# A change to a kernel

A Trainium2 kernel in raw Bass. Each change is traced through the code before it is run; then its result is given, and at the end why.

## The kernel

This version passes the check below.

~~~python
from contextlib import ExitStack
import numpy as np
import concourse.bass as bass
from concourse import mybir
ALU = mybir.AluOpType
ACT = mybir.ActivationFunctionType
F32 = mybir.dt.float32
F32R = mybir.dt.float32r
U32 = mybir.dt.uint32
I32 = mybir.dt.int32
P = 128
F = 32
D = 64
O = 128
H = O // 2
TB = 8
N = TB * D
G = 4
R = P // G
FF = 2 * F
C1 = F // G
LAG = 2
UNROLL = 4
FIRST = LAG + 2
GROUPS = [("exact", [0]), ("pool", [1, 2]), ("vec", [3]), ("pool", [4, 5]), ("vec", [6]), ("pool", [7])]
GN = len(GROUPS)
POOL_SLOTS = [j for kind, slots in GROUPS if kind == "pool" for j in slots]
VEC_SLOTS = [j for kind, slots in GROUPS if kind == "vec" for j in slots]
POOL_GROUPS = [n for n in range(GN) if GROUPS[n][0] == "pool"]
NE = sum(kind == "exact" for kind, _ in GROUPS)
GROUPS_OF_HALF = [sum(slots[0] < C1 // 2 for _, slots in GROUPS), GN]
NP, NV, NG = len(POOL_SLOTS), len(VEC_SLOTS), len(POOL_GROUPS)
def dlrm_tower(nc, dense, ids, offsets, table, Wt1, bt1, Wt2, bt2, Wt3, W0, b0, W1, b1, eye, out):
    B, ND = dense.shape
    TILES = B // TB
    STEPS = TILES + LAG
    BG = B // P
    M1, M2 = Wt1.shape[1], Wt2.shape[1]
    K1, K2 = M1 // P, M2 // P
    GJ = TB * F // P
    LAST = FIRST + (STEPS - 2 * FIRST) // UNROLL * UNROLL
    x_dram = nc.dram_tensor("x_dram", (TILES, FF, N), F32)
    def rows(base, row, step_r, step_g, count):
        return bass.AP(x_dram, base + row * N, [[step_r * N, R], [step_g * N, G], [1, count * N]])
    with ExitStack() as ctx:
        def sb(name, shape, dt=F32):
            return ctx.enter_context(nc.sbuf_tensor(name, shape, dt))
        def pb(name, shape):
            return ctx.enter_context(nc.psum_tensor(name, shape, F32))
        def sem(name):
            return ctx.enter_context(nc.semaphore(name))
        idx = sb("idx", [P, TILES * GJ], I32)
        off = sb("off", [P, 1], I32)
        idx_now = sb("idx_now", [P, UNROLL, GJ], I32)
        emb = sb("emb", [P, UNROLL, GJ, D])
        ident = sb("ident", [P, P])
        w0x = sb("w0x", [P, 4, P])
        w04 = sb("w04", [P, 2, P], F32R)
        w1x = sb("w1x", [P, NE, 2, P])
        w1_hi = sb("w1_hi", [P, C1, 2, P], F32R)
        w1_lo = sb("w1_lo", [P, C1, 2, P], F32R)
        ws = sb("ws", [P, F // 2])
        ws_hi = sb("ws_hi", [P, F // 2], F32R)
        b0_sb = sb("b0_sb", [P, 1])
        b1_sb = sb("b1_sb", [P, 1])
        x4 = sb("x4", [P, 2, N])
        s0 = sb("s0", [P, 2, 4, N])
        x4p = sb("x4p", [P, N])
        z4p = sb("z4p", [P, N])
        s1 = sb("s1", [P, 2, C1, N])
        hid = sb("hid", [H, N])
        hid4 = sb("hid4", [P, 2, 2, N])
        z0 = sb("z0", [P, 2, 2, N])
        z04 = sb("z04", [P, N], F32R)
        z1x = sb("z1x", [P, NE, 2, N])
        z1 = sb("z1", [P, NP, 2, N])
        z1_hi = sb("z1_hi", [P, C1, 2, N], F32R)
        z1_lo = sb("z1_lo", [P, C1, 2, N], F32R)
        junk = sb("junk", [P, 2, TB, D])
        z_flat = z1[:, :, :, :].rearrange("p a k n -> p (a k n)")
        w0 = z_flat[:, 0:F * F]
        w1 = z_flat[:, F * F:F * F + H * F]
        at = F * F + H * F
        w0_flat = z_flat[:, at:at + 16 * F]
        w0s = w0_flat.rearrange("p (i s) -> p s i", s=16)
        w04_flat = z_flat[:, at + 16 * F:at + 24 * F]
        w04s = w04_flat.rearrange("p (v h a i w) -> p v h a i w", v=2, h=2, a=2, w=2)
        h1 = z_flat[:, 0:K1 * B].rearrange("p (k b) -> p k b", k=K1)
        h2 = z_flat[:, K1 * B:(K1 + K2) * B].rearrange("p (k b) -> p k b", k=K2)
        dense_sb = sb("dense_sb", [P, BG, ND])
        zA = sb("zA", [P, B])
        zB = sb("zB", [P, B])
        wtA = sb("wtA", [P, M1])
        wtB = sb("wtB", [P, M1])
        wt2 = sb("wt2", [P, K1, M2])
        wt3 = sb("wt3", [P, K2])
        bt1_sb = sb("bt1_sb", [P, K1])
        bt2_sb = sb("bt2_sb", [P, K2])
        y = sb("y", [1, B])
        out0 = pb("out0", [P, N])
        out1 = pb("out1", [P, 2, N])
        f0 = pb("f0", [P, N])
        f1 = pb("f1", [P, 2, N])
        zv = pb("zv", [P, 2, N])
        wbanks = [out1[:, 0, :], out1[:, 1, :], f1[:, 0, :], f1[:, 1, :]]
        mlp1 = [out0[:, :], f0[:, :], zv[:, 0, :], zv[:, 1, :]]
        mlp2 = [f1[:, 0, :], f1[:, 1, :]]
        mlp3 = out1[0:1, 0, :]
        def w_of(j):
            return wbanks[j // 2][:, j % 2 * 2 * P:(j % 2 + 1) * 2 * P]
        idx_in = sem("idx_in")
        idx_ready = sem("idx_ready")
        idx_copied = sem("idx_copied")
        gathered = [sem(f"gathered{k}") for k in range(UNROLL)]
        stored = [sem(f"stored{k}") for k in range(UNROLL)]
        x4_in = [sem(f"x4_in{k}") for k in range(2)]
        s0_in = [[sem(f"s0_in{k}{h}") for h in range(2)] for k in range(2)]
        pair_in = sem("pair_in")
        s1_in = [[sem(f"s1_in{k}{h}") for h in range(2)] for k in range(2)]
        hid4_in = [sem(f"hid4_in{k}") for k in range(2)]
        w_in = sem("w_in")
        c_in = sem("c_in")
        b_in = sem("b_in")
        m_in = sem("m_in")
        zeroed = sem("zeroed")
        w0s_done = sem("w0s_done")
        ws_done = sem("ws_done")
        transposed = sem("transposed")
        w_hi_done = sem("w_hi_done")
        w_lo_done = sem("w_lo_done")
        dense_t_done = sem("dense_t_done")
        dense_done = sem("dense_done")
        f0_done = sem("f0_done")
        f1_done = sem("f1_done")
        mult0_done = sem("mult0_done")
        f4_done = sem("f4_done")
        mult4_done = sem("mult4_done")
        mult1_done = sem("mult1_done")
        hi0_done = sem("hi0_done")
        hi_pool_done = sem("hi_pool_done")
        hi_vec_done = sem("hi_vec_done")
        hi_first_done = sem("hi_first_done")
        lo0_done = sem("lo0_done")
        lo_pool_done = sem("lo_pool_done")
        lo_vec_done = sem("lo_vec_done")
        lo_first_done = sem("lo_first_done")
        prod0_done = sem("prod0_done")
        prod1_done = sem("prod1_done")
        hid_done = sem("hid_done")
        sum0_done = sem("sum0_done")
        sum1_done = sem("sum1_done")
        m1_done = sem("m1_done")
        h1_done = sem("h1_done")
        m2_done = sem("m2_done")
        h2_done = sem("h2_done")
        m3_done = sem("m3_done")
        y_done = sem("y_done")
        y_out = sem("y_out")
        def steps(eng, body):
            for i in range(FIRST):
                body(i, i)
            with eng.Fori(0, (LAST - FIRST) // UNROLL) as turn:
                for r in range(UNROLL):
                    body(turn * UNROLL + (FIRST + r), FIRST + UNROLL + r)
            for i in range(LAST, STEPS):
                body(i, i)
        def landed(t, model, ring, each):
            return (t - (model % ring - ring)) * (each // ring)
        GATHERS, STORES, X4S, S0S, S1S, HIDS = 16 * GJ, 16, 16, 16, 16, 32
        block = ctx.enter_context(nc.Block())
        @block.sync
        def _(sp):
            sp.dma_start(idx[:, :], ids).then_inc(idx_in, 16)
            sp.dma_start(w0, W0).then_inc(w_in, 16)
            sp.dma_start(ident[:, :], eye).then_inc(c_in, 16)
            sp.dma_start(w1, W1).then_inc(c_in, 16)
            def now(x):
                if not isinstance(x, int):
                    sp.compute_val(x)
                return x
            def base_of(t):
                now(t * (FF * N) * 4)
                return t * (FF * N)
            def store(t, model):
                buf = model % UNROLL
                base, got = base_of(t), now(landed(t, model, UNROLL, GATHERS))
                src = emb[:, buf, :, :].rearrange("p j d -> p (j d)")
                dst = bass.AP(x_dram, base, [[N, F], [GJ * D, G], [F * N, 2], [1, GJ * D]])
                sp.wait_ge(gathered[buf], got)
                sp.dma_start(dst, src.unsqueeze(1).broadcast_to([P, 2, GJ * D])).then_inc(stored[buf], 16)
            def load0(t, model):
                buf = model % 2
                base, kept = base_of(t), now(landed(t, model, UNROLL, STORES))
                copied, used = now(t - 1), now(2 * (t - 1))
                src_x4 = rows(base, 0, 1, 0, 1)
                src_s = [rows(base, 2 * k, 1, 4, 2) for k in range(2)]
                sp.wait_ge(stored[model % UNROLL], kept)
                if model >= 2:
                    sp.wait_ge(f0_done, copied)
                    sp.wait_ge(mult0_done, used)
                sp.dma_start(x4[:, buf, :], src_x4).then_inc(x4_in[buf], 16)
                for k in range(2):
                    sp.dma_start(s0[:, buf, 2 * k:2 * k + 2, :].rearrange("p k n -> p (k n)"), src_s[k]).then_inc(s0_in[buf][k], 16)
            def load_pair(t, model):
                base = base_of(t)
                kept, used = [now(landed(t + a, model + a, UNROLL, STORES)) for a in range(2)], now(t)
                for a in range(2):
                    sp.wait_ge(stored[(model + a) % UNROLL], kept[a])
                if model >= 2:
                    sp.wait_ge(mult4_done, used)
                for part in range(2):
                    for a in range(2):
                        p = part * H + a * R
                        for dst, row in ((x4p, 0), (z4p, F // 2)):
                            src = bass.AP(x_dram, base + (a * FF + row) * N, [[N, F // 2], [0, 2], [1, N]])
                            sp.dma_start(dst[p:p + R, :], src).then_inc(pair_in, 16)
            def load1(t, model):
                buf, n = model % 2, C1 // 2
                base, used = base_of(t), [now(GN * (t - 2) + g) for g in GROUPS_OF_HALF]
                for half in range(2):
                    src = rows(base, half * n, 0, C1, n)
                    if model >= 2:
                        sp.wait_ge(mult1_done, used[half])
                    sp.dma_start(s1[:, buf, half * n:(half + 1) * n, :].rearrange("p c n -> p (c n)"), src).then_inc(s1_in[buf][half], 16)
            def copies(t, model):
                read, made = now(t - 1), now(t + 1)
                if model >= 2:
                    sp.wait_ge(f1_done, read)
                sp.wait_ge(hid_done, made)
                for half in range(2):
                    sp.dma_start(hid4[:, model % 2, half, :],
                                 hid[half * R:(half + 1) * R, :].unsqueeze(1).broadcast_to([R, G, N])).then_inc(hid4_in[model % 2], 16)
            store(0, 0)
            store(1, 1)
            load0(0, 0)
            load_pair(0, 0)
            store(2, 2)
            def body(i, model):
                if model == 0:
                    load0(1, 1)
                    return
                if model + 2 < TILES:
                    store(i + 2, model + 2)
                if model + 1 < TILES:
                    load0(i + 1, model + 1)
                if 0 <= model + 1 - LAG < TILES:
                    load1(i + (1 - LAG), model + 1 - LAG)
                if 0 <= model - 1 < TILES:
                    copies(i - 1, model - 1)
                if model % 2 == 1 and model + 1 < TILES:
                    load_pair(i + 1, model + 1)
                if model == TILES:
                    sp.wait_ge(zeroed, 2)
                    sp.dma_start(wtA[0:ND, :], Wt1[3 * H:3 * H + ND, :]).then_inc(m_in, 16)
                    sp.dma_start(wtA[H:P, :], Wt1[0:H, :]).then_inc(m_in, 16)
                    sp.dma_start(wtB[:, :], Wt1[H:3 * H, :]).then_inc(m_in, 16)
                    sp.dma_start(wt2[:, :, :], Wt2.rearrange("(k p) n -> p k n", p=P)).then_inc(m_in, 16)
                    sp.dma_start(wt3[:, :], Wt3.rearrange("(k p) n -> p (k n)", p=P), allow_slow_non_contiguous=True).then_inc(m_in, 16)
                    sp.dma_start(bt1_sb[:, :], bt1.rearrange("(k p) -> p k", p=P), allow_slow_non_contiguous=True).then_inc(m_in, 16)
                    sp.dma_start(bt2_sb[:, :], bt2.rearrange("(k p) -> p k", p=P), allow_slow_non_contiguous=True).then_inc(m_in, 16)
            steps(sp, body)
            sp.wait_ge(y_done, 1)
            sp.dma_start(out.rearrange("(a b) n -> a (b n)", a=1), y[:, :]).then_inc(y_out, 16)
            sp.wait_ge(y_out, 16)
        @block.gpsimd
        def _(pool):
            nc.gpsimd.memset(wtA[:, :], 0.0).then_inc(zeroed, 1)
            nc.gpsimd.memset(zA[:, :], 0.0).then_inc(zeroed, 1)
            pool.wait_ge(idx_ready, 1)
            def gather(indices, buf, j):
                pool.indirect_dma_start(
                    emb[:, buf, j, :], None, table,
                    bass.IndirectOffsetOnAxis(ap=indices.bitcast(U32), axis=0),
                ).then_inc(gathered[buf], 16)
            for t in range(UNROLL):
                for j in range(GJ):
                    gather(idx[:, t * GJ + j:t * GJ + j + 1], t, j)
            def body(i, model):
                if model + UNROLL < TILES:
                    buf = model % UNROLL
                    pool.wait_ge(stored[buf], landed(i, model, UNROLL, STORES))
                    nc.gpsimd.tensor_copy(idx_now[:, buf, :], idx[:, bass.ds((i + UNROLL) * GJ, GJ)]).then_inc(idx_copied, 1)
                    pool.wait_ge(idx_copied, i + 1)
                def low(k):
                    s = POOL_SLOTS[k]
                    g = [n for n in range(NG) if POOL_SLOTS[k] in GROUPS[POOL_GROUPS[n]][1]][0]
                    pool.wait_ge(hi_pool_done, NG * (i - LAG) + g + 1)
                    nc.gpsimd.tensor_tensor(z1_lo[:, s, :, :], z1[:, k, :, :], z1_hi[:, s, :, :].bitcast(F32),
                                            ALU.subtract).then_inc(lo_pool_done, 1)
                if model >= LAG:
                    low(0)
                    low(1)
                if model + UNROLL < TILES:
                    for j in range(GJ):
                        gather(idx_now[:, buf, j:j + 1], buf, j)
                if model >= LAG:
                    for k in range(2, NP):
                        low(k)
            steps(pool, body)
        @block.scalar
        def _(act):
            act.dma_start(off[:, :], offsets).then_inc(idx_in, 16)
            act.dma_start(b0_sb[:, :], b0.rearrange("(o a) -> o a", a=1)).then_inc(b_in, 16)
            act.dma_start(b1_sb[:, :], b1.rearrange("(o a) -> o a", a=1)).then_inc(b_in, 16)
            act.dma_start(dense_sb[:, :, :], dense.rearrange("(g p) n -> p g n", p=P)).then_inc(b_in, 16)
            def fixed0(t, model):
                act.wait_ge(x4_in[model % 2], landed(t, model, 2, X4S))
                if model > 0:
                    act.wait_ge(mult0_done, 2 * t)
                if model % 2 == 1:
                    act.wait_ge(lo0_done, t + 1)
                nc.scalar.activation(f0[:, :], x4[:, model % 2, :], ACT.Copy).then_inc(f0_done, 1)
            def fixed4(t):
                act.wait_ge(pair_in, 64 * (t + 2))
                act.wait_ge(mult0_done, 2 * t + 2)
                nc.scalar.activation(f0[:, :], x4p[:, :], ACT.Copy).then_inc(f4_done, 2)
            act.wait_ge(transposed, 1)
            nc.scalar.activation(w0x[:, :, :], f1[:, 0, :].rearrange("p (c n) -> p c n", n=P), ACT.Copy).then_inc(w_hi_done, 1)
            act.wait_ge(transposed, 2)
            nc.scalar.activation(w04[:, :, :], f1[:, 1, 0:2 * P].rearrange("p (a n) -> p a n", a=2), ACT.Copy).then_inc(w_hi_done, 1)
            fixed0(0, 0)
            for j in range(C1):
                act.wait_ge(transposed, 3 + j // 2)
                src = w_of(j).rearrange("p (c n) -> p c n", n=P)
                if j < NE:
                    nc.scalar.activation(w1x[:, j, :, :], src, ACT.Copy).then_inc(w_hi_done, 1)
                nc.scalar.activation(w1_hi[:, j, :, :], src, ACT.Copy).then_inc(w_hi_done, 1)
            act.wait_ge(b_in, 16 * 3)
            def fixed1(t, model):
                act.wait_ge(hid4_in[model % 2], landed(t, model, 2, HIDS))
                if model > 0:
                    act.wait_ge(mult1_done, GN * t)
                nc.scalar.activation(f1[:, :, :], hid4[:, model % 2, :, :], ACT.Copy).then_inc(f1_done, 1)
            def hidden(t, model):
                act.wait_ge(prod0_done, 3 * t + 3)
                if model >= 1:
                    act.wait_ge(hid4_in[(model - 1) % 2], landed(t - 1, model - 1, 2, HIDS))
                nc.scalar.activation(hid[:, :], out0[0:H, :], ACT.Relu, bias=b0_sb[0:H, :]).then_inc(hid_done, 1)
            def sums0(t):
                for r in range(TB):
                    done = nc.scalar.activation(junk[H:P, 0, r, :], out0[H:P, r * D:(r + 1) * D], ACT.Relu,
                                                bias=b0_sb[H:P, :], accum_out=zA[H:P, bass.ds(t * TB + r, 1)])
                done.then_inc(sum0_done, 1)
            def sums1(t, model):
                act.wait_ge(prod1_done, C1 * t + C1)
                for r in range(TB):
                    done = nc.scalar.activation(junk[:, 1, r, :], out1[:, model % 2, r * D:(r + 1) * D], ACT.Relu,
                                                bias=b1_sb[:, :], accum_out=zB[:, bass.ds(t * TB + r, 1)])
                done.then_inc(sum1_done, 1)
            def high(t, model, g):
                kind, slots = GROUPS[g]
                a, n = slots[0], len(slots)
                act.wait_ge(mult1_done, GN * t + g + 1)
                if model > 0:
                    act.wait_ge(prod1_done, C1 * (t - 1) + slots[-1] + 1)
                if kind == "pool":
                    k = POOL_SLOTS.index(slots[0])
                    nc.scalar.activation(z1_hi[:, a:a + n, :, :], z1[:, k:k + n, :, :], ACT.Copy).then_inc(hi_pool_done, 1)
                else:
                    nc.scalar.activation(z1_hi[:, a, :, :], zv[:, :, :], ACT.Copy).then_inc(hi_vec_done, 1)
            def high_first(t, model):
                act.wait_ge(mult1_done, GN * t + 1)
                if model > 1:
                    act.wait_ge(prod1_done, C1 * (t - 2) + 1)
                nc.scalar.activation(z1_hi[:, 0, :, :], zv[:, :, :], ACT.Copy).then_inc(hi_first_done, 2)
            def body(i, model):
                t, mt = i - LAG, model - LAG
                pair = model % 2 == 0
                if mt >= 0:
                    fixed1(t, mt)
                if model < TILES and pair:
                    fixed4(i)
                if 1 <= model <= TILES:
                    hidden(i - 1, model - 1)
                if pair:
                    if 1 <= model <= TILES:
                        sums0(i - 1)
                    if model < TILES:
                        act.wait_ge(mult4_done, i + 2)
                        if model > 0:
                            act.wait_ge(prod0_done, 3 * i)
                        nc.scalar.activation(z04[:, :], f0[:, :], ACT.Copy).then_inc(hi0_done, 2)
                if mt >= 1:
                    high(t - 1, mt - 1, 5)
                if not pair:
                    if mt >= 0:
                        high_first(t, mt)
                    if 1 <= model <= TILES:
                        sums0(i - 1)
                if mt >= 0:
                    high(t, mt, 1)
                    high(t, mt, 2)
                if mt >= 2 and pair:
                    sums1(t - 2, mt - 2)
                if model + 1 < TILES:
                    fixed0(i + 1, model + 1)
                if mt >= 2 and not pair:
                    sums1(t - 2, mt - 2)
                if mt >= 0:
                    high(t, mt, 3)
                    high(t, mt, 4)
            steps(act, body)
            high(TILES - 1, TILES - 1, 5)
            for t in (TILES - 2, TILES - 1):
                act.wait_ge(sum1_done, t)
                sums1(t, t)
            act.wait_ge(m_in, 16 * 7)
            for k in range(K1):
                act.wait_ge(m1_done, k + 1)
                nc.scalar.activation(h1[:, k, :], mlp1[k], ACT.Relu, bias=bt1_sb[:, k:k + 1]).then_inc(h1_done, 1)
            for k in range(K2):
                act.wait_ge(m2_done, k + 1)
                nc.scalar.activation(h2[:, k, :], mlp2[k], ACT.Relu, bias=bt2_sb[:, k:k + 1]).then_inc(h2_done, 1)
            act.wait_ge(m3_done, 1)
            nc.scalar.activation(y[:, :], mlp3, ACT.Copy).then_inc(y_done, 1)
        @block.vector
        def _(dve):
            dve.wait_ge(idx_in, 32)
            nc.vector.tensor_tensor(idx[:, :], idx[:, :], off[:, 0:1].broadcast_to([P, TILES * GJ]), ALU.add).then_inc(idx_ready, 1)
            dve.wait_ge(w_in, 16)
            step = F + 1
            def run(at, n):
                return w0[:, at:at + step * (n - 1) + 1:step]
            nc.vector.tensor_tensor(ws[:, :], run(F // 2, F // 2), run(F * (F // 2), F // 2), ALU.add).then_inc(ws_done, 1)
            nc.vector.memset(w04_flat, 0.0).then_inc(ws_done, 1)
            nc.vector.tensor_copy(w0s[:, 0, :], run(0, F))
            for s in range(1, F // 2):
                nc.vector.tensor_tensor(w0s[:, s, 0:F - s], run(s, F - s), run(F * s, F - s), ALU.add)
                last = nc.vector.tensor_tensor(w0s[:, s, F - s:F], run(F * (F - s), s), run(F - s, s), ALU.add)
            last.then_inc(w0s_done, 1)
            dve.wait_ge(ws_done, 2)
            nc.vector.tensor_copy(ws_hi[:, :], ws[:, :]).then_inc(ws_done, 1)
            dve.wait_ge(ws_done, 3)
            for v in range(2):
                for h in range(2):
                    nc.vector.tensor_copy(w04s[:, v, h, v, :, 0], ws_hi[:, :].bitcast(F32))
                    last = nc.vector.tensor_tensor(w04s[:, v, h, v, :, 1], ws[:, :], ws_hi[:, :].bitcast(F32), ALU.subtract)
            last.then_inc(w0s_done, 1)
            def weights_low():
                for j in range(C1):
                    dve.wait_ge(w_hi_done, 2 + NE + j // 2 * 2 + 2)
                    src = w_of(j).rearrange("p (c n) -> p c n", n=P)
                    nc.vector.tensor_tensor(w1_lo[:, j, :, :], src, w1_hi[:, j, :, :].bitcast(F32),
                                            ALU.subtract).then_inc(w_lo_done, 1)
                dve.wait_ge(dense_t_done, 1)
                dve.wait_ge(zeroed, 2)
                nc.vector.tensor_copy(zA[0:ND, :], zv[0:ND, 1, :]).then_inc(dense_done, 1)
            def low(t, v):
                dve.wait_ge(hi_vec_done, NV * t + v + 1)
                a = VEC_SLOTS[v]
                nc.vector.tensor_tensor(z1_lo[:, a, :, :], zv[:, :, :], z1_hi[:, a, :, :].bitcast(F32),
                                        ALU.subtract).then_inc(lo_vec_done, 1)
            def low_first(t):
                dve.wait_ge(hi_first_done, t + 1)
                nc.vector.tensor_tensor(z1_lo[:, 0, :, :], zv[:, :, :], z1_hi[:, 0, :, :].bitcast(F32),
                                        ALU.subtract).then_inc(lo_first_done, 2)
            def mult1(t, mt, g):
                kind, slots = GROUPS[g]
                j, n = slots[0], len(slots)
                if kind == "exact" and mt % 2 == 1:
                    dve.wait_ge(lo_vec_done, NV * t)
                    dst = zv[:, :, :].unsqueeze(1)
                elif kind == "exact":
                    dst = z1x[:, j:j + 1, :, :]
                    if mt > 0:
                        dve.wait_ge(prod1_done, C1 * (t - 1) + j + 1)
                elif kind == "pool":
                    k = POOL_SLOTS.index(j)
                    dst = z1[:, k:k + n, :, :]
                    if mt > 0:
                        dve.wait_ge(lo_pool_done, NP * (t - 1) + k + n)
                else:
                    dst = zv[:, :, :].unsqueeze(1)
                nc.vector.tensor_tensor(dst, s1[:, mt % 2, j:j + n, :].unsqueeze(2).broadcast_to([P, n, 2, N]),
                                        f1[:, :, :].unsqueeze(1).broadcast_to([P, n, 2, N]), ALU.mult).then_inc(mult1_done, 1)
            def body(i, model):
                t, mt = i - LAG, model - LAG
                buf = model % 2
                first_of_pair = model < TILES and model % 2 == 0
                if model < TILES:
                    dve.wait_ge(f0_done, i + 1)
                    for k in range(2):
                        dve.wait_ge(s0_in[buf][k], landed(i, model, 2, S0S))
                        if model > 0:
                            dve.wait_ge(prod0_done, 3 * (i - 1) + k + 1)
                        nc.vector.tensor_tensor(z0[:, k, :, :], s0[:, buf, 2 * k:2 * k + 2, :],
                                                f0[:, :].unsqueeze(1).broadcast_to([P, 2, N]), ALU.mult).then_inc(mult0_done, 1)
                if model == 0:
                    weights_low()
                if mt >= 1:
                    low(t - 1, 1)
                def mult4():
                    dve.wait_ge(f4_done, i + 2)
                    nc.vector.tensor_tensor(f0[:, :], z4p[:, :], f0[:, :], ALU.mult).then_inc(mult4_done, 2)
                def low0():
                    dve.wait_ge(hi0_done, i + 2)
                    nc.vector.tensor_tensor(z04[H:P, :], f0[H:P, :], z04[H:P, :].bitcast(F32), ALU.subtract).then_inc(lo0_done, 2)
                if mt < 0:
                    if first_of_pair:
                        mult4()
                        low0()
                    return
                dve.wait_ge(f1_done, t + 1)
                dve.wait_ge(s1_in[mt % 2][0], landed(t, mt, 2, S1S))
                mult1(t, mt, 0)
                if first_of_pair:
                    mult4()
                mult1(t, mt, 1)
                if first_of_pair:
                    low0()
                if mt % 2 == 1:
                    low_first(t)
                    dve.wait_ge(lo_first_done, t + 1)
                elif mt > 0:
                    dve.wait_ge(lo_vec_done, NV * t)
                mult1(t, mt, 2)
                dve.wait_ge(s1_in[mt % 2][1], landed(t, mt, 2, S1S))
                mult1(t, mt, 3)
                low(t, 0)
                dve.wait_ge(lo_vec_done, NV * t + 1)
                mult1(t, mt, 4)
                mult1(t, mt, 5)
            steps(dve, body)
            low(TILES - 1, 1)
        @block.tensor
        def _(pe):
            pe.wait_ge(c_in, 32)
            pe.wait_ge(w0s_done, 1)
            for k in range(4):
                last = nc.tensor.transpose(f1[:, 0, k * P:(k + 1) * P], w0_flat[:, k::4], ident[:, :])
            last.then_inc(transposed, 1)
            pe.wait_ge(w0s_done, 2)
            for a in range(2):
                last = nc.tensor.transpose(f1[:, 1, a * P:(a + 1) * P], w04_flat[:, a * P:(a + 1) * P], ident[:, :])
            last.then_inc(transposed, 1)
            for n in range(C1 // 2):
                if n >= 2:
                    pe.wait_ge(w_hi_done, n - 1)
                for j in (2 * n, 2 * n + 1):
                    for half in range(2):
                        last = nc.tensor.transpose(w_of(j)[:, half * P:(half + 1) * P],
                                                   w1[:, half * R * F + j:(half + 1) * R * F:C1], ident[:, :])
                last.then_inc(transposed, 1)
            pe.wait_ge(b_in, 16 * 3)
            for g in range(BG):
                last = nc.tensor.transpose(zv[0:ND, 1, g * P:(g + 1) * P], dense_sb[:, g, :], ident[:, :])
            last.then_inc(dense_t_done, 1)
            def pairs0(i, model):
                if model == 0:
                    pe.wait_ge(w_hi_done, 2)
                if model > 0:
                    pe.wait_ge(hid_done, i)
                    pe.wait_ge(sum0_done, i)
                for k in range(2):
                    pe.wait_ge(mult0_done, 2 * i + k + 1)
                    for h in range(2):
                        last = nc.tensor.matmul(out0[:, :], w0x[:, 2 * k + h, :], z0[:, k, h, :],
                                                start=(k == 0 and h == 0), stop=False)
                    last.then_inc(prod0_done, 1)
            def rest0(i, model):
                pe.wait_ge(lo0_done, i + 2 - model % 2)
                nc.tensor.matmul(out0[:, :], w04[:, model % 2, :], z04[:, :], start=False, stop=True).then_inc(prod0_done, 1)
            def split(t, model, j, stop):
                for h in range(2):
                    passes = [(w1_hi, z1_hi), (w1_lo, z1_hi), (w1_hi, z1_lo)]
                    for n, (w, z) in enumerate(passes):
                        last = nc.tensor.matmul(out1[:, model % 2, :], w[:, j, h, :], z[:, j, h, :],
                                                start=(j == 0 and h == 0 and n == 0), stop=(stop and h == 1 and n == 2))
                last.then_inc(prod1_done, 1)
            def first1(t, model):
                if model == 0:
                    pe.wait_ge(w_hi_done, 2 + C1 + NE)
                    pe.wait_ge(w_lo_done, C1)
                if model > 1:
                    pe.wait_ge(sum1_done, t - 1)
                if model % 2 == 1:
                    pe.wait_ge(lo_first_done, t + 1)
                    split(t, model, 0, False)
                    return
                for j in range(NE):
                    pe.wait_ge(mult1_done, GN * t + j + 1)
                    for h in range(2):
                        last = nc.tensor.matmul(out1[:, model % 2, :], w1x[:, j, h, :], z1x[:, j, h, :],
                                                start=(j == 0 and h == 0), stop=False)
                    last.then_inc(prod1_done, 1)
            def top_of_zA():
                pe.wait_ge(m_in, 16 * 7)
                pe.wait_ge(sum0_done, TILES)
                for k in range(K1):
                    nc.tensor.matmul(mlp1[k], wtA[:, k * P:(k + 1) * P], zA[:, :], start=True, stop=False)
            def split1(t, model):
                for j in range(NE, C1):
                    if j in VEC_SLOTS:
                        pe.wait_ge(lo_vec_done, NV * t + VEC_SLOTS.index(j) + 1)
                    else:
                        pe.wait_ge(lo_pool_done, NP * t + POOL_SLOTS.index(j) + 1)
                    split(t, model, j, j == C1 - 1)
            def body(i, model):
                if model < TILES:
                    pairs0(i, model)
                if model >= LAG:
                    first1(i - LAG, model - LAG)
                if model < TILES:
                    rest0(i, model)
                if model >= LAG:
                    split1(i - LAG, model - LAG)
            steps(pe, body)
            top_of_zA()
            pe.wait_ge(sum1_done, TILES)
            for k in range(K1):
                nc.tensor.matmul(mlp1[k], wtB[:, k * P:(k + 1) * P], zB[:, :], start=False, stop=True).then_inc(m1_done, 1)
            for j in range(K2):
                for k in range(K1):
                    pe.wait_ge(h1_done, k + 1)
                    last = nc.tensor.matmul(mlp2[j], wt2[:, k, j * P:(j + 1) * P], h1[:, k, :], start=(k == 0), stop=(k == K1 - 1))
                last.then_inc(m2_done, 1)
            for k in range(K2):
                pe.wait_ge(h2_done, k + 1)
                last = nc.tensor.matmul(mlp3, wt3[:, k:k + 1], h2[:, k, :], start=(k == 0), stop=(k == K2 - 1))
            last.then_inc(m3_done, 1)
_WEIGHTS = ["W_top1", "b_top1", "W_top2", "b_top2", "W_top3", "L0_rec_W0", "L0_rec_b0", "L0_rec_W1", "L0_rec_b1"]
def kernel(**inputs):
    import numpy as _np
    import concourse.bacc as _bacc
    from concourse import mybir as _mybir
    from concourse.bass_utils import run_bass_kernel_spmd as _run
    nc = _bacc.Bacc("TRN2", target_bir_lowering=False, num_devices=1)
    arrays = {}
    def give(name, a):
        arrays[f"in_{name}"] = a
        return nc.dram_tensor(f"in_{name}", a.shape, _mybir.dt.from_np(a.dtype), kind="ExternalInput").ap()
    tables = [inputs[f"tbl_{f}"] for f in range(F)]
    starts = _np.cumsum([0] + [t.shape[0] for t in tables])[:F].astype(_np.int32)
    assert sum(t.shape[0] for t in tables) < 2 ** 24
    dense = give("dense_ctx", _np.ascontiguousarray(inputs["dense_ctx"]))
    lists = _np.asarray(inputs["ids"]).reshape(-1, G, TB // G, F).transpose(3, 1, 0, 2)
    ids = give("ids", _np.ascontiguousarray(lists.reshape(P, -1)))
    offsets = give("offsets", _np.ascontiguousarray(_np.repeat(starts, G)[:, None]))
    table = give("tables", _np.concatenate(tables, axis=0))
    weights = [give(name, _np.ascontiguousarray(inputs[name])) for name in _WEIGHTS]
    eye = give("eye", _np.eye(P, dtype=_np.float32))
    out = nc.dram_tensor("out", (inputs["ids"].shape[0], 1), _mybir.dt.float32, kind="ExternalOutput").ap()
    dlrm_tower(nc, dense, ids, offsets, table, *weights, eye, out)
    r = _run(nc, [arrays], core_ids=[0])
    return r.results[0]["out"]
~~~

## The check

Each version is built for the chip and then run in the instruction-level simulator with its race detector on. The run must end, and the outputs must be finite and agree with the reference within bounds. A version can fail by a data race, a semaphore race, a deadlock, NaN or inf, wrong values, a read of memory that it has not written, or a refusal by the build. The simulator fills memory that was never written with NaN and refuses most reads of bytes that still belong to an earlier tile.

## Change 1, to the kernel above

~~~diff
--- before.py
+++ after.py
@@ -59,7 +59,9 @@
         w1x = sb("w1x", [P, NE, 2, P])
         w1_hi = sb("w1_hi", [P, C1, 2, P], F32R)
         w1_lo = sb("w1_lo", [P, C1, 2, P], F32R)
+        sel = sb("sel", [H, 2, P])
         ws = sb("ws", [P, F // 2])
+        w0n = sb("w0n", [H, P])
         ws_hi = sb("ws_hi", [P, F // 2], F32R)
         b0_sb = sb("b0_sb", [P, 1])
         b1_sb = sb("b1_sb", [P, 1])
@@ -84,7 +86,9 @@
         w0_flat = z_flat[:, at:at + 16 * F]
         w0s = w0_flat.rearrange("p (i s) -> p s i", s=16)
         w04_flat = z_flat[:, at + 16 * F:at + 24 * F]
+        w0n_flat = z_flat[:, at + 24 * F:at + 26 * F]
         w04s = w04_flat.rearrange("p (v h a i w) -> p v h a i w", v=2, h=2, a=2, w=2)
+        xn = z1x[0:H, 0, :, :]
         h1 = z_flat[:, 0:K1 * B].rearrange("p (k b) -> p k b", k=K1)
         h2 = z_flat[:, K1 * B:(K1 + K2) * B].rearrange("p (k b) -> p k b", k=K2)
         dense_sb = sb("dense_sb", [P, BG, ND])
@@ -115,6 +119,7 @@
         stored = [sem(f"stored{k}") for k in range(UNROLL)]
         x4_in = [sem(f"x4_in{k}") for k in range(2)]
         s0_in = [[sem(f"s0_in{k}{h}") for h in range(2)] for k in range(2)]
+        xn_in = [sem(f"xn_in{k}") for k in range(2)]
         pair_in = sem("pair_in")
         s1_in = [[sem(f"s1_in{k}{h}") for h in range(2)] for k in range(2)]
         hid4_in = [sem(f"hid4_in{k}") for k in range(2)]
@@ -123,6 +128,7 @@
         b_in = sem("b_in")
         m_in = sem("m_in")
         zeroed = sem("zeroed")
+        xn_zero = sem("xn_zero")
         w0s_done = sem("w0s_done")
         ws_done = sem("ws_done")
         transposed = sem("transposed")
@@ -130,9 +136,11 @@
         w_lo_done = sem("w_lo_done")
         dense_t_done = sem("dense_t_done")
         dense_done = sem("dense_done")
+        sel_done = sem("sel_done")
         f0_done = sem("f0_done")
         f1_done = sem("f1_done")
         mult0_done = sem("mult0_done")
+        multn_done = sem("multn_done")
         f4_done = sem("f4_done")
         mult4_done = sem("mult4_done")
         mult1_done = sem("mult1_done")
@@ -166,6 +174,8 @@
                 body(i, i)
         def landed(t, model, ring, each):
             return (t - (model % ring - ring)) * (each // ring)
+        def spread(t, model):
+            return landed(t, model, 2, HIDS) - (HIDS if model % 2 == 0 else 0)
         GATHERS, STORES, X4S, S0S, S1S, HIDS = 16 * GJ, 16, 16, 16, 16, 32
         block = ctx.enter_context(nc.Block())
         @block.sync
@@ -201,12 +211,17 @@
                 sp.dma_start(x4[:, buf, :], src_x4).then_inc(x4_in[buf], 16)
                 for k in range(2):
                     sp.dma_start(s0[:, buf, 2 * k:2 * k + 2, :].rearrange("p k n -> p (k n)"), src_s[k]).then_inc(s0_in[buf][k], 16)
+            def load_rest(t):
+                src = bass.AP(x_dram, (t * FF + F // 2) * N, [[N, F // 2], [1, N]])
+                sp.wait_ge(stored[t], STORES)
+                sp.wait_ge(xn_zero, 1)
+                sp.dma_start(xn[G - 1:H:G, t, :], src).then_inc(xn_in[t], 16)
             def load_pair(t, model):
                 base = base_of(t)
-                kept, used = [now(landed(t + a, model + a, UNROLL, STORES)) for a in range(2)], now(t)
+                kept, used = [now(landed(t + a, model + a, UNROLL, STORES)) for a in range(2)], now(t - 2)
                 for a in range(2):
                     sp.wait_ge(stored[(model + a) % UNROLL], kept[a])
-                if model >= 2:
+                if model >= 4:
                     sp.wait_ge(mult4_done, used)
                 for part in range(2):
                     for a in range(2):
@@ -233,11 +248,12 @@
             store(0, 0)
             store(1, 1)
             load0(0, 0)
-            load_pair(0, 0)
+            load_rest(0)
             store(2, 2)
             def body(i, model):
                 if model == 0:
                     load0(1, 1)
+                    load_rest(1)
                     return
                 if model + 2 < TILES:
                     store(i + 2, model + 2)
@@ -245,7 +261,7 @@
                     load0(i + 1, model + 1)
                 if 0 <= model + 1 - LAG < TILES:
                     load1(i + (1 - LAG), model + 1 - LAG)
-                if 0 <= model - 1 < TILES:
+                if 1 <= model - 1 < TILES:
                     copies(i - 1, model - 1)
                 if model % 2 == 1 and model + 1 < TILES:
                     load_pair(i + 1, model + 1)
@@ -264,6 +280,7 @@
             sp.wait_ge(y_out, 16)
         @block.gpsimd
         def _(pool):
+            nc.gpsimd.memset(xn[:, :, :], 0.0).then_inc(xn_zero, 1)
             nc.gpsimd.memset(wtA[:, :], 0.0).then_inc(zeroed, 1)
             nc.gpsimd.memset(zA[:, :], 0.0).then_inc(zeroed, 1)
             pool.wait_ge(idx_ready, 1)
@@ -307,17 +324,20 @@
                 act.wait_ge(x4_in[model % 2], landed(t, model, 2, X4S))
                 if model > 0:
                     act.wait_ge(mult0_done, 2 * t)
-                if model % 2 == 1:
-                    act.wait_ge(lo0_done, t + 1)
+                if 1 <= model <= 2:
+                    act.wait_ge(multn_done, t)
+                elif model % 2 == 1:
+                    act.wait_ge(lo0_done, t - 1)
                 nc.scalar.activation(f0[:, :], x4[:, model % 2, :], ACT.Copy).then_inc(f0_done, 1)
             def fixed4(t):
-                act.wait_ge(pair_in, 64 * (t + 2))
+                act.wait_ge(pair_in, 64 * t)
                 act.wait_ge(mult0_done, 2 * t + 2)
                 nc.scalar.activation(f0[:, :], x4p[:, :], ACT.Copy).then_inc(f4_done, 2)
             act.wait_ge(transposed, 1)
             nc.scalar.activation(w0x[:, :, :], f1[:, 0, :].rearrange("p (c n) -> p c n", n=P), ACT.Copy).then_inc(w_hi_done, 1)
             act.wait_ge(transposed, 2)
-            nc.scalar.activation(w04[:, :, :], f1[:, 1, 0:2 * P].rearrange("p (a n) -> p a n", a=2), ACT.Copy).then_inc(w_hi_done, 1)
+            nc.scalar.activation(w04[:, :, :], f1[:, 1, 0:2 * P].rearrange("p (a n) -> p a n", a=2), ACT.Copy)
+            nc.scalar.activation(w0n[:, :], f1[0:H, 1, 2 * P:3 * P], ACT.Copy).then_inc(w_hi_done, 1)
             fixed0(0, 0)
             for j in range(C1):
                 act.wait_ge(transposed, 3 + j // 2)
@@ -326,15 +346,17 @@
                     nc.scalar.activation(w1x[:, j, :, :], src, ACT.Copy).then_inc(w_hi_done, 1)
                 nc.scalar.activation(w1_hi[:, j, :, :], src, ACT.Copy).then_inc(w_hi_done, 1)
             act.wait_ge(b_in, 16 * 3)
+            act.wait_ge(zeroed, 2)
             def fixed1(t, model):
-                act.wait_ge(hid4_in[model % 2], landed(t, model, 2, HIDS))
-                if model > 0:
-                    act.wait_ge(mult1_done, GN * t)
+                act.wait_ge(hid4_in[model % 2], spread(t, model))
+                act.wait_ge(mult1_done, GN * t)
                 nc.scalar.activation(f1[:, :, :], hid4[:, model % 2, :, :], ACT.Copy).then_inc(f1_done, 1)
             def hidden(t, model):
                 act.wait_ge(prod0_done, 3 * t + 3)
-                if model >= 1:
-                    act.wait_ge(hid4_in[(model - 1) % 2], landed(t - 1, model - 1, 2, HIDS))
+                if model == 1:
+                    act.wait_ge(f1_done, 1)
+                elif model > 1:
+                    act.wait_ge(hid4_in[(model - 1) % 2], spread(t - 1, model - 1))
                 nc.scalar.activation(hid[:, :], out0[0:H, :], ACT.Relu, bias=b0_sb[0:H, :]).then_inc(hid_done, 1)
             def sums0(t):
                 for r in range(TB):
@@ -366,18 +388,18 @@
             def body(i, model):
                 t, mt = i - LAG, model - LAG
                 pair = model % 2 == 0
-                if mt >= 0:
+                if mt >= 1:
                     fixed1(t, mt)
-                if model < TILES and pair:
+                if LAG <= model < TILES and pair:
                     fixed4(i)
                 if 1 <= model <= TILES:
                     hidden(i - 1, model - 1)
                 if pair:
                     if 1 <= model <= TILES:
                         sums0(i - 1)
-                    if model < TILES:
-                        act.wait_ge(mult4_done, i + 2)
-                        if model > 0:
+                    if LAG <= model < TILES:
+                        act.wait_ge(mult4_done, i)
+                        if model > LAG:
                             act.wait_ge(prod0_done, 3 * i)
                         nc.scalar.activation(z04[:, :], f0[:, :], ACT.Copy).then_inc(hi0_done, 2)
                 if mt >= 1:
@@ -422,7 +444,7 @@
             def run(at, n):
                 return w0[:, at:at + step * (n - 1) + 1:step]
             nc.vector.tensor_tensor(ws[:, :], run(F // 2, F // 2), run(F * (F // 2), F // 2), ALU.add).then_inc(ws_done, 1)
-            nc.vector.memset(w04_flat, 0.0).then_inc(ws_done, 1)
+            nc.vector.memset(z_flat[:, at + 16 * F:at + 26 * F], 0.0).then_inc(ws_done, 1)
             nc.vector.tensor_copy(w0s[:, 0, :], run(0, F))
             for s in range(1, F // 2):
                 nc.vector.tensor_tensor(w0s[:, s, 0:F - s], run(s, F - s), run(F * s, F - s), ALU.add)
@@ -430,12 +452,16 @@
             last.then_inc(w0s_done, 1)
             dve.wait_ge(ws_done, 2)
             nc.vector.tensor_copy(ws_hi[:, :], ws[:, :]).then_inc(ws_done, 1)
+            nc.vector.tensor_copy(w0n_flat[:, G - 1::G], ws[:, :])
             dve.wait_ge(ws_done, 3)
             for v in range(2):
                 for h in range(2):
                     nc.vector.tensor_copy(w04s[:, v, h, v, :, 0], ws_hi[:, :].bitcast(F32))
                     last = nc.vector.tensor_tensor(w04s[:, v, h, v, :, 1], ws[:, :], ws_hi[:, :].bitcast(F32), ALU.subtract)
             last.then_inc(w0s_done, 1)
+            dve.wait_ge(c_in, 32)
+            nc.vector.tensor_copy(sel[:, :, :].rearrange("p h (r g) -> p (h r) g", g=G),
+                                  ident[0:H, 0:H].unsqueeze(2).broadcast_to([H, H, G])).then_inc(sel_done, 1)
             def weights_low():
                 for j in range(C1):
                     dve.wait_ge(w_hi_done, 2 + NE + j // 2 * 2 + 2)
@@ -462,7 +488,9 @@
                     dst = zv[:, :, :].unsqueeze(1)
                 elif kind == "exact":
                     dst = z1x[:, j:j + 1, :, :]
-                    if mt > 0:
+                    if mt == 0:
+                        dve.wait_ge(prod0_done, 6)
+                    else:
                         dve.wait_ge(prod1_done, C1 * (t - 1) + j + 1)
                 elif kind == "pool":
                     k = POOL_SLOTS.index(j)
@@ -476,7 +504,7 @@
             def body(i, model):
                 t, mt = i - LAG, model - LAG
                 buf = model % 2
-                first_of_pair = model < TILES and model % 2 == 0
+                first_of_pair = LAG <= model < TILES and model % 2 == 0
                 if model < TILES:
                     dve.wait_ge(f0_done, i + 1)
                     for k in range(2):
@@ -485,20 +513,20 @@
                             dve.wait_ge(prod0_done, 3 * (i - 1) + k + 1)
                         nc.vector.tensor_tensor(z0[:, k, :, :], s0[:, buf, 2 * k:2 * k + 2, :],
                                                 f0[:, :].unsqueeze(1).broadcast_to([P, 2, N]), ALU.mult).then_inc(mult0_done, 1)
+                if model < 2:
+                    dve.wait_ge(xn_in[model], 16)
+                    nc.vector.tensor_tensor(xn[:, model, :], xn[:, model, :], f0[0:H, :], ALU.mult).then_inc(multn_done, 1)
                 if model == 0:
                     weights_low()
                 if mt >= 1:
                     low(t - 1, 1)
                 def mult4():
-                    dve.wait_ge(f4_done, i + 2)
+                    dve.wait_ge(f4_done, i)
                     nc.vector.tensor_tensor(f0[:, :], z4p[:, :], f0[:, :], ALU.mult).then_inc(mult4_done, 2)
                 def low0():
-                    dve.wait_ge(hi0_done, i + 2)
+                    dve.wait_ge(hi0_done, i)
                     nc.vector.tensor_tensor(z04[H:P, :], f0[H:P, :], z04[H:P, :].bitcast(F32), ALU.subtract).then_inc(lo0_done, 2)
                 if mt < 0:
-                    if first_of_pair:
-                        mult4()
-                        low0()
                     return
                 dve.wait_ge(f1_done, t + 1)
                 dve.wait_ge(s1_in[mt % 2][0], landed(t, mt, 2, S1S))
@@ -531,7 +559,8 @@
             last.then_inc(transposed, 1)
             pe.wait_ge(w0s_done, 2)
             for a in range(2):
-                last = nc.tensor.transpose(f1[:, 1, a * P:(a + 1) * P], w04_flat[:, a * P:(a + 1) * P], ident[:, :])
+                nc.tensor.transpose(f1[:, 1, a * P:(a + 1) * P], w04_flat[:, a * P:(a + 1) * P], ident[:, :])
+            last = nc.tensor.transpose(f1[0:H, 1, 2 * P:3 * P], w0n_flat, ident[:, :])
             last.then_inc(transposed, 1)
             for n in range(C1 // 2):
                 if n >= 2:
@@ -558,7 +587,11 @@
                                                 start=(k == 0 and h == 0), stop=False)
                     last.then_inc(prod0_done, 1)
             def rest0(i, model):
-                pe.wait_ge(lo0_done, i + 2 - model % 2)
+                if model < 2:
+                    pe.wait_ge(multn_done, model + 1)
+                    nc.tensor.matmul(out0[:, :], w0n[:, :], xn[:, model, :], start=False, stop=True).then_inc(prod0_done, 1)
+                    return
+                pe.wait_ge(lo0_done, i - model % 2)
                 nc.tensor.matmul(out0[:, :], w04[:, model % 2, :], z04[:, :], start=False, stop=True).then_inc(prod0_done, 1)
             def split(t, model, j, stop):
                 for h in range(2):
@@ -595,6 +628,14 @@
                     else:
                         pe.wait_ge(lo_pool_done, NP * t + POOL_SLOTS.index(j) + 1)
                     split(t, model, j, j == C1 - 1)
+            def select1():
+                pe.wait_ge(hid_done, 1)
+                pe.wait_ge(sel_done, 1)
+                pe.wait_ge(w_hi_done, 2 + C1 + NE)
+                pe.wait_ge(w_lo_done, C1)
+                for half in range(2):
+                    last = nc.tensor.matmul(f1[:, half, :], sel[:, half, :], hid[:, :], start=True, stop=True)
+                last.then_inc(f1_done, 1)
             def body(i, model):
                 if model < TILES:
                     pairs0(i, model)
@@ -602,6 +643,8 @@
                     first1(i - LAG, model - LAG)
                 if model < TILES:
                     rest0(i, model)
+                if model == 0:
+                    select1()
                 if model >= LAG:
                     split1(i - LAG, model - LAG)
             steps(pe, body)
~~~

### Trace

1. The hunks in order.
- New `sel` [64,2,128] and `w0n` [64,128].
- `w0n_flat`, 64 columns of `z_flat`; `xn`, an alias of `z1x[0:H, 0, :, :]`.
- Semaphores `xn_in` (two), `xn_zero`, `sel_done`, `multn_done`; function `spread`.
- SP: `load_rest(0)`, `load_rest(1)`; `load_pair` starts at tile 2; `copies` starts at tile 1.
- Pool: memset of `xn`.
- ACT: new counts in `fixed0`, `fixed4`, `fixed1`, `hidden`; a copy into `w0n`; a wait on `zeroed`.
- DVE: wider memset, `w0n_flat` copy, `sel` copy, `xn` product, `prod0_done` wait at `mt == 0`, counts less 2.
- PE: one more transpose, `rest0` for tiles 0 and 1, `select1` writing both `f1` banks.

2. Does the space fit? TILES is B/8. `mlp1` has 4 banks and `mlp2` 2, so B, M1 ≤ 512 and M2 ≤ 256. Upper sum per partition with B = 512, M1 = 512, M2 = 256: idx 512, emb 2048, ident 512, w0x 2048, w04 1024, w1x 1024, w1_hi and w1_lo 16384, ws and ws_hi 128, x4 4096, s0 16384, x4p and z4p 4096, s1 32768, hid 2048, hid4 8192, z0 8192, z04 2048, z1x 4096, z1 20480, z1_hi and z1_lo 65536, junk 4096, zA and zB 4096, wtA and wtB 4096, wt2 4096, y 2048. That is 210048. Seven small tensors at 32 bytes give 224, and dense_sb is at most 1024 (ND ≤ 64). With 1024 + 512 added the total is 212832, against 224 − 16 KiB, about 208 KiB, from the Trainium skill's SBUF page. It just fits in the largest case, with next to no margin; ND is not printed, and builder constants are not visible, so a small risk stays.

3. `z_flat` has 5·2·512 = 5120 columns; `at` = 3072 and `at + 26 * F` = 3904. In bounds. The memset covers columns 3584 to 3903, both weight areas.

4. Is the replacement term the same mathematics? `s0` partition 4r+g carries rows r+4g+c, so shifts 0 to 15 are done there. Shift 16 remains. `x4` partition 4r+g holds x_r. `xn[G-1:H:G, t, :]` is partitions 3, 7, ..., 63, 16 of them, filled from rows 16 to 31, so partition 4i+3 becomes x_i·x_{i+16}. `w0n_flat[:, G - 1::G]` puts `ws` column i at 4i+3, where `ws` sums W[i, i+16] and W[i+16, i]. The transpose gives `w0n[4i+3, o]`. They match for all 128 outputs. The other rows are 0 times finite `f0`, with zero weights.

5. Who writes `w0n_flat` and `ws` first? `ws` and the memset both raise `ws_done`; the copy follows `wait_ge(ws_done, 2)`. It precedes the `last` that raises `w0s_done` to 2 on the same in-order DVE queue, and PE waits for 2. The ACT copy into `w04` lost its increment, but the next ACT instruction raises `w_hi_done`, still to 2; ACT is strict FIFO. PE overwrites `f1` bank 1 at n=3 only after `w_hi_done` ≥ 2. The bank is free by then.

6. Operands: `xn` times `f0[0:H, :]` has one PSUM input. The step of four partitions is dim 0 of a DMA, not a later dim; the DMA rule the Trainium skill gives restricts only later dims. Compute operands on `xn` use step one from partition 0. `sel` rearranged merges h (128) with r (32·4 = 128), a uniform step, giving [64,64,4] on both sides; `c_in` 32 covers `ident`.

7. `xn` first use: Pool memset raises `xn_zero`, SP waits for 1, the DMA raises `xn_in[t]` to 16, DVE waits 16. `stored[t]` ≥ 16 guards the DRAM rows. Each edge is a semaphore, so the unfilled rows are ordered too.

8. Trip 0. ACT `fixed0(0)`; DVE two products (`mult0_done` 2), then the `xn` product (`multn_done` 1), then `weights_low`. PE `pairs0(0)` gives `prod0_done` 2, `rest0(0)` 3. ACT `fixed0(1)` waits 2 and 1, so `f0` is free. PE `select1` waits `hid_done` 1, made by ACT `hidden(0, 0)` in body 1, which needs only `prod0_done` 3. It also waits `w_hi_done` 11 (2+8+1, all raised before ACT's loop) and `w_lo_done` 8. No cycle, and the `w_of` data in `f1` are consumed before overwrite.

9. `select1` values: `sel[q, half, 4r+g]` is 1 for q = 32·half + r, so `f1[4r+g, half]` = `hid[32·half + r]`, the layout `copies` produced. 

10. Trip 1. DVE: `mult0_done` 4, `multn_done` 2. PE: `rest0(1)` brings `prod0_done` to 6. ACT `fixed0(2)` waits `multn_done` 2. SP `load_pair(2, 2)` waits `stored[2]`, `stored[3]` at 16; eight DMAs give 128.

11. Trip 2. ACT `fixed4(2)` waits `pair_in` 128 and `mult0_done` 6. DVE reaches 6 after `prod0_done` 5. `hidden(1, 1)` waits `prod0_done` 6 and `f1_done` 1, which says PE has read `hid`. DVE waits `f1_done` 1, then `prod0_done` 6 before writing `z1x`; both `xn` matmuls have finished. Then `mult4` waits `f4_done` 2, ACT waits `mult4_done` 2, `low0` waits `hi0_done` 2, PE waits `lo0_done` 2. All met exactly by the +2 increments.

12. Trip 3 and 4. `fixed0(3)` waits `lo0_done` 2. `hidden(2)` waits `spread(1, 1)` = 32, one pair of copies. `hidden(3)` waits `spread(2, 2)` = 64−32 = 32, since slot 0 has no copy for tile 0. `load_pair(4)` waits `mult4_done` 2; z04 for tile 4 waits `prod0_done` 12. `copies(3)` waits `f1_done` 2, raised by `fixed1(1)`. In the loop at t = 8 slot 0 needs (8+2)·16−32 = 128, four copies (2, 4, 6, 8). Last trips use the same formulas.

13. Can PE's and ACT's increments of `f1_done` meet one wait? `fixed1(1)` waits `mult1_done` 6, which follows DVE's wait for `f1_done` 1. They are ordered.

14. What did the removed tile-0 `mult4`/`low0` order? `rest0(0)` used to follow `weights_low`, with its `zeroed` wait. `sums0(0)` can now run earlier and writes `zA[H:P]`; Pool's memset of `zA` must be complete. `act.wait_ge(zeroed, 2)` before the loop closes that. `out1` stays guarded by `first1`'s waits and `w_of` in `f1` by `select1`'s. DVE's dense copy touches `zA[0:ND]`, disjoint.

15. Weighing: the counts close on every trip followed, and no cycle or unordered pair was found. The riskiest access is `mult1` overwriting `xn` in `z1x`, closed by `dve.wait_ge(prod0_done, 6)`; next comes PE's write of `f1`, closed by `w_hi_done` and `w_lo_done`. Residual doubt is the narrow SBUF margin. The forecast is a pass.

Verdict before the run: it passes the check (chance of passing: 86 in 100).

### Result

The version passed the check. It also gave the right result on a Trainium2 chip.

## Why change 1 passed

A near version failed with a data race:

~~~text
RaceCondition: Single-core race (core 0)
WRITE(zA) without proper synchronization with prior op WRITE(zA) which is Pool instruction #7, but this WRITE is only synchronized with Pool instructions through #5.
Prior Instruction I-463 :  PL Memset out=[dt.float32@zA_set:[[512, 128], [1, 512]]] mode=Const constant=0  update:S[zeroed]++1
Current Instruction I-805 : ACT Activation out=[dt.float32@junk_set+65536:[[1024, 64], [1, 64]], dt.float32@zA_set+32768:[[512, 64], [1, 1]]] in=[dt.float32@out0_set+32768:[[512, 64], [1, 64]], dt.float32@b0_sb_set+64:[[1, 64], [1, 1]], 1, 0] func=ActivationFunctionType.Relu 
~~~

From that version to this one:

~~~diff
--- before.py
+++ after.py
@@ -347,4 +347,5 @@
                 nc.scalar.activation(w1_hi[:, j, :, :], src, ACT.Copy).then_inc(w_hi_done, 1)
             act.wait_ge(b_in, 16 * 3)
+            act.wait_ge(zeroed, 2)
             def fixed1(t, model):
                 act.wait_ge(hid4_in[model % 2], spread(t, model))
~~~

Removing the tile-0 `mult4()`/`low0()` removed a hidden ordering. In the kernel before the change `weights_low()` held `dve.wait_ge(zeroed, 2)`. Its `low0()` followed and raised `lo0_done`, PE `rest0` waited for that, and ACT reached `sums0(0)` only after `prod0_done` 3. So Pool's memset of `zA` was finished before `accum_out` wrote `zA[H:P, ...]`.

Now DVE raises `multn_done` before `weights_low()`, and `rest0` for tile 0 waits only for `multn_done` 1. `prod0_done` 3 therefore says nothing about `zeroed`. The added `act.wait_ge(zeroed, 2)`, placed before ACT's `steps`, restores the edge directly.

The near version lacks only that line. Its message names the pair: Pool memset I-463 over all 128 partitions of `zA`, against ACT activation I-805 writing `zA` on 64 partitions with a `junk` output, which is `sums0`. ACT was synchronized through Pool #5 while the memset is #7; #5 is likely the `xn` memset, reached through `xn_zero` and `xn_in`. A late memset could erase the sums; no chip run of the near version is shown (not run).

The deciding rule comes from the code and the message: an engine must be ordered after another engine's earlier write to the same bytes, here by a wait, directly or through a chain, on the semaphore of that write or of a later compute instruction of the writing engine. The Trainium skill's architecture page likewise says engines synchronize only through semaphores.

The trace in hindsight. Step 14 decided it: it asked what the removed tile-0 work had ordered, found the lost `zeroed` edge to `sums0(0)`, and closed it with `act.wait_ge(zeroed, 2)`. That is exactly the near version's race. Step 15 ranked other accesses as riskier, but the real one had been closed.

The recount agrees: 212832 bytes in the largest case against about 208 KiB, `w_hi_done` 11, `pair_in` 128, `f1_done` 2 for `copies(3)`, and four copies giving 128 at t = 8.

The pass settles the doubt left in step 2 about space, where ND and the builder's constants were not printed. The message's 512 columns of `zA` confirm the B that step 2 took as its upper case.

To carry over. When a change removes early work or moves an increment ahead of a block that holds a wait, list every later write that relied on that wait through the chain. Check that each still reaches it, above all another engine's initial memset of an accumulator target.
